# A change to a kernel

A Trainium2 kernel in Tile for eight cores. Each change is traced through the code before it is run; then its result is given, and at the end why.

## The inputs

From the reference program:

~~~python
kernel_name = 'mk_seq_preln_d1_jaxref_r8_d2fe36'
~~~

The reference program's inputs, by name, type and shape, before any split over the cores:

~~~text
L0_attn_x: bfloat16 [32, 256, 128]
L0_attn_norm_weight: bfloat16 [128]
L0_attn_w_qkv: bfloat16 [3072, 128]
L0_attn_w_out: bfloat16 [128, 1024]
L0_attn_persist_mem: bfloat16 [16, 4, 64]
L0_ffn_wf: bfloat16 [128, 128]
L0_ffn_uf: bfloat16 [128, 128]
L0_ffn_bf: bfloat16 [128]
L0_ffn_wi: bfloat16 [128, 128]
L0_ffn_ui: bfloat16 [128, 128]
L0_ffn_bi: bfloat16 [128]
L0_ffn_wc: bfloat16 [128, 128]
L0_ffn_uc: bfloat16 [128, 128]
L0_ffn_bc: bfloat16 [128]
L0_ffn_wo: bfloat16 [128, 128]
L0_ffn_uo: bfloat16 [128, 128]
L0_ffn_bo: bfloat16 [128]
L0_ffn_in_c: bfloat16 [128]
~~~

## The kernel

This version passes the check below. Parts that the changes do not touch are left out, as marked.

~~~python
# ... lines 1 to 7 stand in the diff
F32 = mybir.dt.float32
GROUPS = [list(range(8))]
EPS_LN = 1e-5
EPS_RMS = float(np.finfo(np.float32).eps)
N, DH = 256, 64
NG = 8
def input_shard_spec():
    return {"L0_attn_persist_mem": (("core_a", "core_b", "hbm"), None, None)}
def _rope():
    inv = 1.0 / 10000.0 ** (np.arange(0, DH, 2, dtype=np.float32) / DH)
    fr = np.arange(N, dtype=np.float32)[:, None] * inv[None, :]
    fr = np.repeat(fr, 2, axis=-1)
    sgn = np.where(np.arange(DH) % 2 == 0, -1.0, 1.0)
    cos = np.cos(fr).T
    sin = (np.sin(fr) * sgn).T
    return np.concatenate([np.tile(cos, (2, 2)), np.tile(sin, (2, 2))], 1)
def _consts():
    ident = np.eye(128)
# ... lines 26 to 32 stand in the diff
    kk = np.zeros((128, 2, 32))
    for b in range(4):
        for h in range(2):
            mv[32 * b + 4 * h:32 * b + 4 * h + 4, 2 * b + h] = 1.0
        for j in range(8):
            rep[j, 32 * b + j] = 1.0
    for h in range(2):
        for m in range(4):
            kk[4 * h + m, h, 4 * h + m] = 1.0
    sel = np.zeros((128, 4, 128))
    for g in range(3):
        sel[g, :, 32 * g:32 * g + 32] = 1.0
    one0 = np.zeros((128, 128))
    one0[3, :] = 1.0
# ... lines 47 to 56 stand in the diff
        self.ops, self.banks = [], banks
    def op(self, eng, dur, fn, deps=(), prio=0.0, alloc=(), free=(), lat=0):
# ... lines 59 to 71 stand in the diff
        todo, done = list(self.ops), []
# ... lines 73 to 98 stand in the diff
def kernel(tc, ins, outs):
    nc = tc.nc
    x = ins["L0_attn_x"]
    out = outs[0]
    pid = nc.partition_id()
    rope_d = nc.inline_tensor(_rope().astype(ml_dtypes.bfloat16), name="rope")
    const_np, const2_np = _consts().astype(ml_dtypes.bfloat16), _consts2().astype(ml_dtypes.bfloat16)
    const_d = nc.inline_tensor(const_np, name="consts")
    const2_d = nc.inline_tensor(const2_np, name="consts2")
    class Bank:
        def __init__(self):
            self.first = None
        def mm(self, o, lhsT, rhs, stop=False):
            i = nc.tensor.matmul(o, lhsT=lhsT, rhs=rhs, start=self.first is None, stop=stop, skip_group_check=True)
# ... lines 113 to 119 stand in the diff
        tc.psum_pool(name="big", bufs=6) as pb,
        tc.psum_pool(name="scan", bufs=2) as pscan,
    ):
        B = {}
        T = {}
# ... lines 125 to 130 stand in the diff
        A2 = 1.0 + EPS_RMS
        xl = cp.tile([128, 4, 2, 128], BF, name="xl")
        xlv = x[0:4].rearrange("b (p a) f -> p b a f", a=2)
        cst = cp.tile([128, const_np.shape[1]], BF, name="cst")
        cst2 = cp.tile([128, const2_np.shape[1]], BF, name="cst2")
        nw = cp.tile([128, 1], BF, name="nw")
        nwf = cp.tile([128, 1], F32, name="nwf")
# ... lines 138 to 145 stand in the diff
        fw_names = ["wi", "wf", "wc", "ui", "uf", "uc", "wo", "uo"]
        fraw = cp.tile([128, 8, 128], BF, name="fraw")
        c0 = cp.tile([128, 1], BF, name="c0")
        xres = cp.tile([128, NG, 128], BF, name="xres")
        xrv = x[:, :, :].rearrange("(g t) (r n) f -> r t n g f", t=4, r=8)
        powt = cp.tile([128, 8], F32, name="powt")
        ones_col = cp.tile([128, 1], BF, name="ones_col")
        epst = cp.tile([128, 1], F32, name="epst")
        L = {}
# ... lines 155 to 263 stand in the diff
            bk = Bank()
            pt = take("pm")
            bk.mm(pt[:, 0:64], selrep, pm8[:], stop=True)
            for h in range(2):
                nc.tensor.matmul(pt[64 * h:64 * h + 64, 64:96], lhsT=pm8[:], rhs=selk[:, h], start=False, stop=True, skip_group_check=True, tile_position=(0, 64 * h))
        p1 = op(PE, 200, pm_mm, deps=[L["cst2"], L["pm"]], prio=-40, alloc=["pm"])
        def pm_ev():
            nc.vector.tensor_copy(pmK[:], B["pm"][:, 64:96])
            nc.vector.tensor_tensor(pmV[:], B["pm"][:, 0:64].unsqueeze(1).broadcast_to([128, 8, 64]), mkV.unsqueeze(2).broadcast_to([128, 8, 64]), ALU.mult)
        pm_ok = op(DVE, 700, pm_ev, deps=[p1], prio=-40, free=["pm"])
        woT = cp.tile([128, 8, 128], BF, name="woT")
        def tr8(n, src):
            pt = take(n)[:].bitcast(BF)
            for c in range(8):
                nc.tensor.transpose(pt[:, c * 128:(c + 1) * 128], src[:, c], ident)
        p = op(PE, 500, lambda: tr8("woT", woraw), deps=[L["wo"], L["cst"]], prio=40, alloc=["woT"])
        wo_ok = op(DVE, 600, lambda: nc.vector.tensor_copy(woT[:].rearrange("p c q -> p (c q)"), B["woT"][:].bitcast(BF)), deps=[p], prio=40, free=["woT"])
        fw = cp.tile([128, 3, 128], BF, name="fw")
        fu = cp.tile([128, 2, 3, 128], BF, name="fu")
        fo = cp.tile([128, 2, 128], BF, name="fo")
        bsc = cp.tile([128, 1], F32, name="bsc")
        brT = cp.tile([128, 128], BF, name="brT")
        p = op(PE, 500, lambda: tr8("fr", fraw), deps=[L["fw"], L["cst"]], prio=41, alloc=["fr"])
        def f_ev():
            pt = B["fr"][:].bitcast(BF).rearrange("p (c q) -> p c q", c=8)
            nc.vector.tensor_scalar(fw[:, 0:2], pt[:, 0:2], 0.5, None, ALU.mult)
            nc.vector.tensor_copy(fw[:, 2], pt[:, 2])
            nc.vector.tensor_scalar(fu[:, 0, 0:2], pt[:, 3:5], 0.25, None, ALU.mult)
            nc.vector.tensor_scalar(fu[:, 0, 2], pt[:, 5], 0.5, None, ALU.mult)
            nc.vector.tensor_scalar(fu[:, 1, 0:2], pt[:, 3:5], 0.125, None, ALU.mult)
            nc.vector.tensor_scalar(fu[:, 1, 2], pt[:, 5], 0.25, None, ALU.mult)
            nc.vector.tensor_copy(fo[:, 0], pt[:, 6])
            nc.vector.tensor_scalar(fo[:, 1], pt[:, 7], 0.5, None, ALU.mult)
        f_ok = op(DVE, 1250, f_ev, deps=[p], prio=41, free=["fr"])
        def b_ev():
            nc.vector.memset(bsc[:], 1.0)
            nc.vector.memset(bsc[0:2], 0.5)
            nc.vector.tensor_scalar(brT[:], brow[:], bsc[:, 0:1], None, ALU.mult)
        b_ok = op(DVE, 250, b_ev, deps=[L["fb"], m_init], prio=42)
        send_prev = {"o": gathered[3]}
        H = {}
        def attention(g):
            P = 100.0 * (g + 1)
# ... lines 307 to 315 stand in the diff
                hu = hg[:, u * 512:(u + 1) * 512]
# ... lines 317 to 349 stand in the diff
            for kb in range(2):
                bn = f"v{g}{kb}"
                def vmm(bn=bn, kb=kb):
                    pt = take(bn)
# ... lines 354 to 364 stand in the diff
                t["P1"] = wp.tile([128, 2, 4, 128], BF, name="P1")
            for u in range(3):
                bns = [f"s{g}{u}{hh}" for hh in range(2)]
                def sc(u=u, bns=bns):
                    pts = [take(bn) for bn in bns]
                    bks = [Bank(), Bank()]
                    for hh in range(2):
                        if u < 2:
                            bks[hh].mm(pts[hh][:].rearrange("p (b q) -> p b q", b=2)[:, :, 0:128], ident, maskb.unsqueeze(1).broadcast_to([128, 2, 128]))
                        else:
                            bks[hh].mm(pts[hh][:].rearrange("p (b q) -> p b q", b=4), ident, maskb.unsqueeze(1).broadcast_to([128, 4, 128]))
                    for b in range(2 if u < 2 else 4):
                        for hh in range(2):
                            o = 64 * hh
                            if u < 2:
                                bks[hh].mm(pts[hh][:, b * 256:(b + 1) * 256], t["r", u, 0][o:o + 64, b, 0:128], t["r", u, 1][o:o + 64, b, :], stop=True)
                            else:
                                bks[hh].mm(pts[hh][:, b * 128:(b + 1) * 128], t["r", b // 2, 0][o:o + 64, b % 2, 128:256], t["r", b // 2, 1][o:o + 64, b % 2, 128:256], stop=True)
                mm = op(PE, 550 if u < 2 else 800, sc, deps=[*(rot[u] if u < 2 else rot[0] + rot[1]), H.get(("av", g - 2))], prio=P + 20 + u, alloc=bns)
                H.setdefault(("sc", g), []).append(mm)
# ... lines 385 to 392 left out
            def pmm(bn=bn):
                pt = take(bn)
                for b in range(4):
                    nc.tensor.matmul(pt[32 * b:32 * b + 32, 0:256], lhsT=pmK[:], rhs=t["r", b // 2, 1][:, b % 2, :], start=True, stop=True, tile_position=(0, 32 * b))
            mm = op(PE, 250, pmm, deps=[*rot[0], *rot[1], pm_ok, H.get(("av", g - 2))], prio=P + 23, alloc=[bn])
# ... lines 398 to 405 left out
            for qb in range(2):
                bn = f"o{g}{qb}"
                def av(qb=qb, bn=bn):
# ... lines 409 to 421 left out
                    bpo.mm(po[:], pml, pmV[:].rearrange("p c d -> p (c d)"), stop=True)
                    brs.mm(prs[:, qb * 8:qb * 8 + 8], pml, mkV, stop=True)
                mm = op(PE, 650 if qb == 0 else 900, av, deps=exps[:4] + exps[6:7] + vs[:1] + nrm + [m_init] if qb == 0 else exps + vs + nrm, prio=P + 30 + qb, alloc=[bn, rsb] if qb == 0 else [bn])
                if qb == 0:
                    mm.deps.append((H.get(("tr", g - 2), m_init), 0))
                H["av", g] = mm
                def nr(qb=qb, bn=bn):
                    ri = wp.tile([128, 8], F32, name="ri")
                    nc.vector.reciprocal(ri[:], B[rsb][:, qb * 8:qb * 8 + 8])
                    nc.vector.tensor_tensor(t["O"][:, qb], B[bn][:].rearrange("p (c d) -> p c d", c=8), ri[:].unsqueeze(2).broadcast_to([128, 8, 64]), ALU.mult)
                nrm = [op(DVE, 730, nr, deps=[mm], prio=P + 30 + qb, free=[bn] if qb == 0 else [bn, rsb])]
                t["nrm", qb] = nrm[0]
            bn = f"t{g}"
            evs = []
            for qb in range(2):
                def tr(qb=qb):
                    if qb == 0:
                        take(bn)
                    ptb = B[bn][:].bitcast(BF).rearrange("p (qb b q) -> p qb b q", qb=2, b=4)
                    for b in range(4):
# ... lines 442 to 453 stand in the diff
                CC[g] = (cm, cm.__enter__())
            o_ = op(POOL, 60, opn, deps=[send_prev["o"], *([post_mm[g - 4]] if g >= 4 else [])], prio=-20)
            def snd():
                cc = CC[g][1]
# ... lines 458 to 465 stand in the diff
        post_mm = {}
        def post(g, OTr, arrived):
            P = -10
            bn = f"w{g}"
            t = {}
            def mm():
                pt = take(bn)
                for c in range(8):
                    nc.tensor.matmul(pt[:, 0:128], lhsT=OTr[:, c], rhs=woT[:, c], start=(c == 0), stop=(c == 7))
            o = op(PE, 430, mm, deps=[arrived, wo_ok], prio=P, alloc=[bn])
            post_mm[g] = o
            def a():
                nc.vector.tensor_tensor(x2[:, g], B[bn][:, 0:128], xres[:, g], ALU.add)
                st = wp.tile([128, 6], F32, name="st2")
                t["mv"] = wp.tile([128, 2], F32, name="mv2")
                nc.vector.bn_stats(st[:], x2[:, g])
                nc.vector.bn_aggr(t["mv"][:], st[:])
            o = op(DVE, 600, a, deps=[o, L["xres"]], prio=P, free=[bn])
            def b():
                ve = wp.tile([128, 1], F32, name="ve2")
                nc.gpsimd.tensor_scalar(ve[:], t["mv"][:, 1:2], EPS_LN, None, ALU.add)
                t["rs"] = wp.tile([128, 1], F32, name="rs2")
                nc.gpsimd.tensor_tensor(t["rs"][:], ve[:], powt[:, 0:1], ALU.pow)
            o = op(POOL, 750, b, deps=[o, m_init], prio=P)
            def c():
                t["z"] = wp.tile([128, 128], BF, name="z")
                nc.vector.tensor_scalar(t["z"][:], x2[:, g], t["mv"][:, 0:1], t["rs"][:, 0:1], ALU.subtract, ALU.mult)
            o = op(DVE, 256, c, deps=[o], prio=P)
            bz = f"z{g}"
# ... lines 495 to 500 stand in the diff
            ab = wp.tile([128, 2, 32], BF, name="ab", bufs=3)
            nc.vector.tensor_scalar(ab[:, 0], c0[:, 0:1].broadcast_to([128, 32]), 2.0, None, ALU.mult)
            nc.vector.memset(ab[:, 1], 0.0)
            state["act"], state["ab"] = act, ab
        last = {"ab": op(DVE, 250, scan_init, deps=[L["fb"]], prio=43), "act": None}
        sc_last = {}
        def scan(g, z_ok):
            P = -30
            h = {}
            def pre():
                ps = h["ps"] = pscan.tile([128, 4, 128], F32, name="sc")
                bk = h["bk"] = Bank()
                bk.mm(ps[:].rearrange("p t c -> p (t c)"), brT[:], bsel)
                for k in range(3):
                    bk.mm(ps[:, :, k * 32:(k + 1) * 32], fw[:, k], zT[:, g].rearrange("p (t n) -> p t n", t=4))
            prev = op(PE, 390, pre, deps=[z_ok, f_ok, b_ok, L["cst2"], sc_last.get(g - 2)], prio=P + 1)
            for s in range(4):
                def mm(s=s):
                    for i in range(2):
                        for k in range(3):
                            h["bk"].mm(h["ps"][:, s, k * 32:(k + 1) * 32], fu[:, i, k], state["ab"][:, i], stop=(i == 1))
                m = op(PE, 110, mm, deps=[(last["ab"], 70), prev], prio=P)
                def th(s=s):
                    nc.scalar.activation(state["act"][:, 0:3], h["ps"][:, s, 0:96].rearrange("p (k n) -> p k n", k=3), ACTF.Tanh)
                a = op(ACT, 131, th, deps=[(m, 80), last["act"]], prio=P)
                def v():
                    nab = wp.tile([128, 2, 32], BF, name="ab", bufs=3)
                    act = state["act"]
# ... lines 529 to 568 stand in the diff
~~~

## The check

Each version is built for the chip and then run in the instruction-level simulator with its race detector on. The run must end, and the outputs must be finite and agree with the reference within bounds. A version can fail by a data race, a semaphore race, a deadlock, NaN or inf, wrong values, a read of memory that it has not written, or a refusal by the build. The simulator fills memory that was never written with NaN and refuses most reads of bytes that still belong to an earlier tile. Tile gives a tile its slot at its first write; tiles of one tag take their slots in the order in which the code first writes them, while other ready work may be reordered; a deadlock over slots is found when the kernel is built.

## Change 1, to the kernel above

~~~diff
--- before.py
+++ after.py
@@ -1,7 +1,7 @@
 import numpy as np
 import ml_dtypes
-import concourse.tile as tile
 from concourse import mybir, bass
+from concourse.libnrt import PhysicalAddress, get_dma_mask_from_physical, logical_to_physical_core_id
 ACTF = mybir.ActivationFunctionType
 ALU = mybir.AluOpType
 BF = mybir.dt.bfloat16
@@ -26,7 +26,7 @@
     k = np.arange(128)[:, None]
     q = np.arange(128)[None, :]
     mask = np.where(q >= k, 0.0, -30000.0)
-    return np.concatenate([ident, mask], 1)
+    return np.concatenate([ident, np.eye(128)[np.arange(128) ^ 1], mask], 1)
 def _consts2():
     mv = np.zeros((128, 8))
     rep = np.zeros((128, 128))
@@ -47,10 +47,15 @@
     return np.concatenate([mv, rep, kk.reshape(128, 64), sel.reshape(128, 512), one0], 1)
 class Op:
     def __init__(self, eng, dur, fn, deps, prio, alloc, free, lat):
-        self.eng, self.dur, self.fn, self.prio = eng, dur, fn, prio
+        self.engs = eng if isinstance(eng, dict) else {eng: dur}
+        self.flex = isinstance(eng, dict)
+        self.fn, self.prio = fn, prio
         self.deps = [d if isinstance(d, tuple) else (d, 0) for d in deps if d is not None]
         self.alloc, self.free, self.lat = alloc, free, lat
-        self.start = None
+        self.eng = self.start = self.end = None
+    def trace(self):
+        if self.fn is not None:
+            self.fn(self.eng) if self.flex else self.fn()
 class Plan:
     HOP = 110
     def __init__(self, banks):
@@ -59,13 +64,8 @@
         o = Op(eng, dur, fn, deps, prio, alloc, free, lat)
         self.ops.append(o)
         return o
-    def ready(self, o):
-        t = 0
-        for d, extra in o.deps:
-            if d.start is None:
-                return None
-            t = max(t, d.start + d.dur + d.lat + extra + (self.HOP if d.eng != o.eng else 0))
-        return t
+    def ready(self, o, eng):
+        return max((d.end + d.lat + extra + (self.HOP if d.eng != eng else 0) for d, extra in o.deps), default=0)
     def order(self):
         free_at = {}
         slots = [0] * self.banks
@@ -73,26 +73,28 @@
         while todo:
             best = {}
             for o in todo:
-                r = self.ready(o)
-                if r is None or len(o.alloc) > len(slots):
+                if any(d.start is None for d, _ in o.deps) or len(o.alloc) > len(slots):
                     continue
-                if o.alloc:
-                    r = max(r, sorted(slots)[len(o.alloc) - 1])
-                t = max(r, free_at.get(o.eng, 0))
-                best.setdefault(o.eng, []).append((t, o))
+                bank = sorted(slots)[len(o.alloc) - 1] if o.alloc else 0
+                cand = []
+                for eng, dur in o.engs.items():
+                    t = max(self.ready(o, eng), free_at.get(eng, 0), bank)
+                    cand.append((t + dur, t, eng))
+                _, t, eng = min(cand)
+                best.setdefault(eng, []).append((t, o))
             pick = None
             for eng, c in best.items():
                 t0 = min(t for t, _ in c)
                 t, o = min((c_ for c_ in c if c_[0] <= t0 + 40), key=lambda c_: (c_[1].prio, c_[0]))
                 if pick is None or t < pick[0]:
-                    pick = (t, o)
+                    pick = (t, o, eng)
             assert pick is not None, "no op can run"
-            t, o = pick
-            o.start = t
-            free_at[o.eng] = t + o.dur
+            t, o, eng = pick
+            o.start, o.eng, o.end = t, eng, t + o.engs[eng]
+            free_at[eng] = o.end
             for _ in o.alloc:
                 slots.remove(min(slots))
-            slots += [t + o.dur + self.HOP] * len(o.free)
+            slots += [o.end + self.HOP] * len(o.free)
             todo.remove(o)
             done.append(o)
         return done
@@ -113,7 +115,7 @@
             self.first = self.first or i
             return i
     plan = Plan(6)
-    PE, ACT, DVE, POOL, SP = "PE", "ACT", "DVE", "POOL", "SP"
+    PE, ACT, DVE, POOL, SP, DMAQ = "PE", "ACT", "DVE", "POOL", "SP", "DMAQ"
     with (
         tc.sbuf_pool(name="const", bufs=1) as cp,
         tc.sbuf_pool(name="work", bufs=2) as wp,
@@ -125,6 +127,11 @@
         def take(n):
             B[n] = pb.tile([128, 512], F32, name="bank")
             return B[n]
+        def cpy(eng, o, i):
+            if eng == ACT:
+                nc.scalar.copy(o, i)
+            else:
+                nc.vector.tensor_copy(o, i)
         def dma(o, i, eng=None):
             (eng or nc.sync).dma_start(out=o, in_=i)
         op = plan.op
@@ -138,8 +145,10 @@
         wraw = cp.tile([128, 3, 128], BF, name="wraw")
         wqkv = ins["L0_attn_w_qkv"][:, :].rearrange("(s r p) f -> r p s f", s=3, r=8)
         tab = cp.tile([128, 2, 2, 256], BF, name="tab")
-        xall = cp.tile([128, 4, 2, 128], BF, name="xall")
-        xv = x[:, :, :].rearrange("(j r) (p a) f -> r p j a f", r=8, a=2)
+        xall = cp.tile([128, 3, 2, 128], BF, name="xall")
+        xv = x[4:28].rearrange("(k r) (p a) f -> r p k a f", r=8, a=2)
+        xhalf = cp.tile([128, 128], BF, name="xhalf")
+        xhv = x[28:32].rearrange("b (s p) f -> (b s) p f", s=2)
         pm8 = cp.tile([128, 64], BF, name="pm8")
         woraw = cp.tile([128, 8, 128], BF, name="woraw")
         brow = cp.tile([128, 128], BF, name="brow")
@@ -155,109 +164,128 @@
         m_init = op(POOL, 300, lambda: (
             nc.gpsimd.memset(powt[:], -0.5), nc.gpsimd.memset(ones_col[:], 1.0),
             nc.gpsimd.memset(pm8[:], 0.0), nc.gpsimd.memset(brow[:], 0.0)), prio=-100)
+        warm = cp.tile([128, 512], BF, name="warm")
+        w_init = op(DVE, 150, lambda: nc.vector.memset(warm[:], 0.0), prio=-101)
+        def warm_up():
+            pt = take("warm")
+            for i in range(9):
+                nc.tensor.matmul(pt[:], lhsT=warm[:, 0:128], rhs=warm[:], start=True, stop=True)
+        o = op(PE, 3500, warm_up, deps=[w_init], prio=-101, alloc=["warm"])
+        op(DVE, 10, lambda: nc.vector.tensor_copy(warm[:, 0:1], B["warm"][:, 0:1]), deps=[o], prio=-101, free=["warm"])
         e_init = op(DVE, 30, lambda: nc.vector.memset(epst[:], EPS_LN * EPS_RMS), prio=-100)
-        def load(nm, fn, lat=2100, eng=SP, n=1, deps=()):
-            L[nm] = op(eng, 360 * n, fn, deps=deps, prio=-100 + len(L) * 0.1, lat=lat)
-        load("xl0", lambda: dma(xl[:, 0:2], xlv[:, 0:2]))
-        load("cst", lambda: dma(cst[:], const_d[:, :], nc.scalar), eng=ACT)
-        load("nw", lambda: dma(nw[:], ins["L0_attn_norm_weight"][:].rearrange("(p o) -> p o", o=1), nc.scalar), eng=ACT)
-        load("xl1", lambda: dma(xl[:, 2:4], xlv[:, 2:4], nc.scalar), eng=ACT)
-        load("w", lambda: dma(wraw[:], wqkv[bass.ds(pid, 1)].rearrange("o p s f -> (o p) s f")), lat=2900)
-        load("tab", lambda: dma(tab[:].rearrange("p c b n -> p (c b n)"), rope_d[:, :]), lat=3300)
-        load("xall", lambda: dma(xall[:], xv[bass.ds(pid, 1)].rearrange("o p j a f -> (o p) j a f")), lat=3600)
-        load("cst2", lambda: dma(cst2[:], const2_d[:, :]), lat=3600)
-        load("pm", lambda: dma(pm8[0:8, :], ins["L0_attn_persist_mem"][:, :, :].rearrange("h m d -> (h m) d")), lat=3000, deps=[m_init])
-        load("wo", lambda: dma(woraw[:], ins["L0_attn_w_out"][:, :].rearrange("o (c d) -> o c d", c=8)), lat=3400)
+        def load(nm, fn, size, eng=SP, n=1, deps=()):
+            i = op(eng, 380 * n, fn, deps=deps, prio=-100 + len(L) * 0.1)
+            L[nm] = op(DMAQ, size, None, deps=[(i, 700)], prio=-100 + len(L) * 0.1, lat=900)
+        load("xl0", lambda: dma(xl[:, 0:2], xlv[:, 0:2]), 364)
+        load("cst", lambda: dma(cst[:], const_d[:, :], nc.scalar), 364, eng=ACT)
+        load("nw", lambda: dma(nw[:], ins["L0_attn_norm_weight"][:].rearrange("(p o) -> p o", o=1), nc.scalar), 56, eng=ACT)
+        load("xl1", lambda: dma(xl[:, 2:4], xlv[:, 2:4], nc.scalar), 364, eng=ACT)
+        op(SP, 950, None, prio=-99.85)
+        load("w", lambda: dma(wraw[:], wqkv[bass.ds(pid, 1)].rearrange("o p s f -> (o p) s f")), 546)
+        load("tab", lambda: dma(tab[:].rearrange("p c b n -> p (c b n)"), rope_d[:, :]), 760)
+        load("xall", lambda: dma(xall[:], xv[bass.ds(pid, 1)].rearrange("o p k a f -> (o p) k a f")), 600)
+        load("xhalf", lambda: dma(xhalf[:], xhv[bass.ds(pid, 1)].rearrange("o p f -> (o p) f")), 182)
+        load("cst2", lambda: dma(cst2[:], const2_d[:, :]), 650)
+        load("pm", lambda: dma(pm8[0:8, :], ins["L0_attn_persist_mem"][:, :, :].rearrange("h m d -> (h m) d")), 10, deps=[m_init])
+        load("wo", lambda: dma(woraw[:], ins["L0_attn_w_out"][:, :].rearrange("o (c d) -> o c d", c=8)), 794)
         def ld_f():
             for i, nm in enumerate(fw_names):
                 dma(fraw[:, i], ins["L0_ffn_" + nm][:, :])
-        load("fw", ld_f, n=8)
+        load("fw", ld_f, 1400, n=8)
         def ld_b():
             for nm, k in {"bi": 0, "bf": 1, "bc": 2, "bo": 3}.items():
                 dma(brow[k:k + 1, :], ins["L0_ffn_" + nm][:].rearrange("(o m) -> o m", o=1))
             dma(c0[:], ins["L0_ffn_in_c"][:].rearrange("(p o) -> p o", o=1))
-        load("fb", ld_b, n=5, deps=[m_init])
+        load("fb", ld_b, 100, n=5, deps=[m_init])
         def ld_x():
             for t in range(4):
                 dma(xres[32 * t:32 * t + 32], xrv[bass.ds(pid, 1), t].rearrange("o n g f -> (o n) g f"))
-        load("xres", ld_x, n=4)
+        load("xres", ld_x, 1460, n=4)
         ident = cst[:, 0:128]
-        maskb = cst[:, 128:256]
+        perm = cst[:, 128:256]
+        maskb = cst[:, 256:384]
         mkV = cst2[:, 0:8]
         selrep = cst2[:, 8:136]
         selk = cst2[:, 136:200].rearrange("p (h c) -> p h c", h=2)
         bsel = cst2[:, 200:712]
         one0 = cst2[:, 712:840]
         hl = cp.tile([128, 4, 256], BF, name="hl")
-        hall = [cp.tile([128, 8, 256], BF, name=f"hall{k}") for k in range(4)]
+        hall = [cp.tile([128, 8, 256 if k < 3 else 128], BF, name=f"hall{k}") for k in range(4)]
         CC = {}
         cvt = op(DVE, 70, lambda: nc.vector.tensor_copy(nwf[:], nw[:]), deps=[L["nw"]], prio=-50)
         def open_gather():
             cm = tc.collective(replica_groups=GROUPS, shared_outs=[h[:] for h in hall], sems=4)
             CC["g"] = (cm, cm.__enter__())
         og = op(POOL, 60, open_gather, prio=-90)
-        def ln1(tag, src, k, load_op, dst, prio, sqrt_on_act, after=()):
-            nb = len(k)
-            st = cp.tile([128, nb, 2, 6], F32, name="st" + tag)
-            mv = cp.tile([128, nb, 2, 2], F32, name="mv" + tag)
-            rs = cp.tile([128, nb, 2], F32, name="rs" + tag)
-            h = cp.tile([128, nb, 2, 128], BF, name="h" + tag)
+        def ln1(tag, tiles, dsts, load_op, prio, sqrt_on_act, after=()):
+            n = len(tiles)
+            st = cp.tile([128, n, 6], F32, name="st" + tag)
+            mv = cp.tile([128, n, 2], F32, name="mv" + tag)
+            rs = cp.tile([128, n], F32, name="rs" + tag)
+            h = cp.tile([128, n, 128], BF, name="h" + tag)
             def stats():
-                for j, kk in enumerate(k):
-                    for a in range(2):
-                        nc.vector.bn_stats(st[:, j, a], src[:, kk, a])
-                for j, kk in enumerate(k):
-                    for a in range(2):
-                        nc.vector.bn_aggr(mv[:, j, a], st[:, j, a])
-            s = op(DVE, nb * 2 * 277, stats, deps=[load_op, *after], prio=prio)
+                for j in range(n):
+                    nc.vector.bn_stats(st[:, j], tiles[j])
+                for j in range(n):
+                    nc.vector.bn_aggr(mv[:, j], st[:, j])
+            s = op(DVE, n * 277, stats, deps=[*load_op, *after], prio=prio)
             if sqrt_on_act:
-                q = op(ACT, 250, lambda: nc.scalar.activation(rs[:], mv[:, :, :, 1], ACTF.Sqrt, scale=A2, bias=epst[:, 0:1]), deps=[s, e_init], prio=prio)
-                r = op(DVE, 80, lambda: nc.vector.reciprocal(rs[:].rearrange("p j a -> p (j a)"), rs[:].rearrange("p j a -> p (j a)")), deps=[q], prio=prio)
+                q = op(ACT, 230, lambda: nc.scalar.activation(rs[:], mv[:, :, 1], ACTF.Sqrt, scale=A2, bias=epst[:, 0:1]), deps=[s, e_init], prio=prio)
+                r = op(DVE, 80, lambda: nc.vector.reciprocal(rs[:], rs[:]), deps=[q], prio=prio)
             else:
                 def rsq():
-                    nc.gpsimd.tensor_scalar(rs[:], mv[:, :, :, 1], A2, EPS_LN * EPS_RMS, ALU.mult, ALU.add)
-                    nc.gpsimd.tensor_tensor(rs[:].rearrange("p j a -> p (j a)"), rs[:].rearrange("p j a -> p (j a)"), powt[:, 0:2 * nb], ALU.pow)
-                r = op(POOL, 900, rsq, deps=[s, m_init], prio=prio)
-            hs = []
-            for j, kk in enumerate(k):
-                for a in range(2):
-                    def ap(j=j, kk=kk, a=a, e=nc.vector):
-                        e.tensor_scalar(h[:, j, a], src[:, kk, a], mv[:, j, a, 0:1], rs[:, j, a:a + 1], ALU.subtract, ALU.mult)
-                    if sqrt_on_act and a == 1:
-                        hs.append(op(POOL, 330, lambda ap=ap: ap(e=nc.gpsimd), deps=[r], prio=prio))
+                    nc.gpsimd.tensor_scalar(rs[:], mv[:, :, 1], A2, EPS_LN * EPS_RMS, ALU.mult, ALU.add)
+                    nc.gpsimd.tensor_tensor(rs[:], rs[:], powt[:, 0:n], ALU.pow)
+                r = op(POOL, 820 + 100 * n, rsq, deps=[s, m_init], prio=prio)
+            out_ops = []
+            for d, (dst, j0, nt, ev_prio) in enumerate(dsts):
+                hs = []
+                for j in range(j0, j0 + nt):
+                    def ap(e, j=j):
+                        (nc.vector if e == DVE else nc.gpsimd).tensor_scalar(h[:, j], tiles[j], mv[:, j, 0:1], rs[:, j:j + 1], ALU.subtract, ALU.mult)
+                    hs.append(op({DVE: 225, POOL: 330}, 0, ap, deps=[r], prio=prio))
+                bn = f"ln{tag}{d}"
+                def tr(bn=bn, j0=j0, nt=nt):
+                    pt = take(bn)[:].bitcast(BF)
+                    for j in range(nt):
+                        nc.tensor.transpose(pt[:, j * 128:(j + 1) * 128], h[:, j0 + j], ident)
+                t = op(PE, nt * 60, tr, deps=[*hs, L["cst"]], prio=prio, alloc=[bn])
+                def ev(bn=bn, nt=nt, dst=dst):
+                    pt = B[bn][:].bitcast(BF)[:, 0:nt * 128]
+                    if nt == 1:
+                        nc.scalar.activation(dst, pt, ACTF.Copy, scale=nwf[:, 0:1])
                     else:
-                        hs.append(op(DVE, 225, ap, deps=[r], prio=prio))
-            def tr():
-                pt = take("ln" + tag)[:].bitcast(BF)[:, 0:nb * 256].rearrange("p (j a c) -> p j a c", j=nb, a=2)
-                for j in range(nb):
-                    for a in range(2):
-                        nc.tensor.transpose(pt[:, j, a], h[:, j, a], ident)
-            t = op(PE, nb * 2 * 107, tr, deps=[*hs, L["cst"]], prio=prio, alloc=["ln" + tag])
-            def ev():
-                for j in range(nb):
-                    pt = B["ln" + tag][:].bitcast(BF)[:, j * 256:(j + 1) * 256].rearrange("p (a c) -> p c a", a=2)
-                    nc.scalar.activation(dst[:, j].rearrange("p (c a) -> p c a", a=2), pt, ACTF.Copy, scale=nwf[:, 0:1])
-            return op(ACT, nb * 265, ev, deps=[t, cvt], prio=prio, free=["ln" + tag])
-        hl_ready = [ln1("l0", xl, (0, 1), L["xl0"], hl[:, 0:2], -60, True),
-                    ln1("l1", xl, (2, 3), L["xl1"], hl[:, 2:4], -59, True)]
+                        pt = pt.rearrange("p (b a c) -> p b a c", a=2, c=128)
+                        for b in range(nt // 2):
+                            nc.scalar.activation(dst[:, b], pt[:, b].rearrange("p a c -> p c a"), ACTF.Copy, scale=nwf[:, 0:1])
+                out_ops.append(op(ACT, nt * 133, ev, deps=[t, cvt], prio=ev_prio, free=[bn]))
+            return out_ops
+        def four(v):
+            return v.rearrange("p b (c a) -> p b c a", a=2)
+        hl_ready = ln1("l0", [xl[:, b, a] for b in (0, 1) for a in range(2)], [(four(hl[:, 0:2]), 0, 4, -60)], [L["xl0"]], -60, True)
+        hl_ready += ln1("l1", [xl[:, b, a] for b in (2, 3) for a in range(2)], [(four(hl[:, 2:4]), 0, 4, -59)], [L["xl1"]], -59, True)
+        hTs = [cp.tile([128, 1, 256], BF, name=f"hT{k}") for k in range(3)] + [cp.tile([128, 128], BF, name="hT3")]
+        done = ln1("k0", [xall[:, 0, a] for a in range(2)], [(four(hTs[0]), 0, 2, -58)], [L["xall"]], -58, False)
+        done += ln1("k1", [xall[:, k, a] for k in (1, 2) for a in range(2)] + [xhalf[:]],
+                    [(four(hTs[1]), 0, 2, 110), (four(hTs[2]), 2, 2, 160), (hTs[3][:], 4, 1, 170)], [L["xall"], L["xhalf"]], 105, False, after=[done[0]])
         gathered = []
-        hTs = [cp.tile([128, 1, 256], BF, name=f"hT{k}") for k in range(4)]
         for k in range(4):
-            r = ln1(f"k{k}", xall, (k,), L["xall"], hTs[k], -58 + k, False, after=[hl_ready[1]] if k == 0 else [])
             def send(k=k):
                 cc = CC["g"][1]
-                inc = cc.remote_dma_broadcast_einops(hall[k][:], hTs[k][:, 0], remote_sem=cc.sems[k], repeat="R p f -> S p R f")
+                inc = cc.remote_dma_broadcast_einops(hall[k][:], hTs[k][:, 0] if k < 3 else hTs[3][:], remote_sem=cc.sems[k], repeat="R p f -> S p R f")
                 cc.wait_inc(cc.sems[k], inc, acquire=[hall[k][:]])
                 if k == 3:
                     CC["g"][0].__exit__(None, None, None)
-            gathered.append(op(POOL, 150, send, deps=[r, (og, 2500)], prio=-58 + k, lat=3600))
-        wT = cp.tile([128, 3, 128], BF, name="wT")
+            P = (-58, 115, 165, 175)[k]
+            o = op(POOL, 150, send, deps=[done[k], (og, 2500), *gathered[-1:]], prio=P)
+            gathered.append(op(DMAQ, 1456 if k < 3 else 728, None, deps=[(o, 300)], prio=P, lat=1300))
+        wT = cp.tile([128, 5, 128], BF, name="wT")
         def w_tr():
             pt = take("wT")[:].bitcast(BF)
-            for i, s in enumerate((1, 0, 2)):
-                nc.tensor.transpose(pt[:, i * 128:(i + 1) * 128], wraw[:, s], ident)
+            for i, (s, m) in enumerate(((1, ident), (0, ident), (2, ident), (1, perm), (0, perm))):
+                nc.tensor.transpose(pt[:, i * 128:(i + 1) * 128], wraw[:, s], m)
         wt = op(PE, 330, w_tr, deps=[L["w"], L["cst"]], prio=-57, alloc=["wT"])
-        w_ok = op(ACT, 370, lambda: nc.scalar.copy(wT[:].rearrange("p c q -> p (c q)"), B["wT"][:].bitcast(BF)[:, 0:384]), deps=[wt], prio=-57, free=["wT"])
+        w_ok = op(ACT, 580, lambda: nc.scalar.copy(wT[:].rearrange("p c q -> p (c q)"), B["wT"][:].bitcast(BF)[:, 0:640]), deps=[wt], prio=-57, free=["wT"])
         pmK = cp.tile([128, 32], BF, name="pmK")
         pmV = cp.tile([128, 8, 64], BF, name="pmV")
         def pm_mm():
@@ -307,9 +335,12 @@
             if g == 0:
                 hg = hl[:].rearrange("p b n -> p (b n)")
                 src = hl_ready
+            elif g < 7:
+                hg = hall[(g - 1) // 2][:, 4 * ((g - 1) % 2):4 * ((g - 1) % 2) + 4, :].rearrange("p b n -> p (b n)")
+                src = [gathered[(g - 1) // 2]] * 2
             else:
-                hg = hall[g // 2][:, 4 * (g % 2):4 * (g % 2) + 4, :].rearrange("p b n -> p (b n)")
-                src = [gathered[g // 2]] * 2
+                hg = hall[3][:].rearrange("p b n -> p (b n)")
+                src = [gathered[3]] * 2
             t = {}
             rot = []
             for u in range(2):
@@ -317,33 +348,37 @@
                 def new_qk(u=u):
                     t["qk", u] = wp.tile([128, 2, 2, 512], BF, name="qk", bufs=3)
                 es = []
-                for i in range(2):
+                for i in range(2 if g else 4):
                     bn = f"p{g}{u}{i}"
-                    mm = op(PE, 213, lambda bn=bn, i=i, hu=hu: nc.tensor.matmul(take(bn)[:], lhsT=wT[:, i], rhs=hu, start=True, stop=True),
-                            deps=[src[u], w_ok, *H.get(("mul", 2 * g + u - 3), [])], prio=P + u, alloc=[bn])
-                    def ev(bn=bn, i=i, u=u, new=new_qk):
+                    mm = op(PE, 213, lambda bn=bn, i=i, hu=hu: nc.tensor.matmul(take(bn)[:], lhsT=wT[:, i if i < 2 else i + 1], rhs=hu, start=True, stop=True),
+                            deps=[src[u], w_ok, *H.get(("mul", 2 * g + u - 3), [])], prio=P + u + i * 0.01, alloc=[bn])
+                    def ev(e, bn=bn, i=i, u=u, new=new_qk):
                         if i == 0:
                             new()
-                        nc.scalar.copy(t["qk", u][:, 0, i], B[bn][:])
-                    es.append(op(ACT, 478, ev, deps=[mm, *es], prio=P + u, free=[bn]))
+                        cpy(e, t["qk", u][:, i // 2, i % 2], B[bn][:])
+                    es.append(op({ACT: 478, DVE: 598}, 0, ev, deps=[mm, *es[:1]], prio=P + u, free=[bn]))
                 def swap(u=u):
                     v = t["qk", u][:].rearrange("(p two) s i n -> two p s (i n)", two=2)
                     dma(v[0, :, 1], v[1, :, 0])
                     dma(v[1, :, 1], v[0, :, 0])
-                sw = op(SP, 720, swap, deps=es, prio=P + u, lat=2300)
+                if g:
+                    sw = op(SP, 760, swap, deps=es, prio=P + u)
+                    sw = [op(DMAQ, 728, None, deps=[(sw, 500)], prio=P + u, lat=900)]
+                else:
+                    sw = es
                 sums = []
                 for i in range(2):
                     def mul(u=u, i=i):
                         m = wp.tile([128, 2, 512], BF, name=f"m{i}", bufs=3)
                         t["m", u, i] = m
                         nc.vector.tensor_tensor(m[:], t["qk", u][:, :, i], tab[:].rearrange("p c b n -> p c (b n)"), ALU.mult)
-                    ml = op(DVE, 602, mul, deps=[sw, L["tab"], H.get(("add", 2 * g + u - 3, i))], prio=P + 10 + u)
+                    ml = op(DVE, 602, mul, deps=[*sw, L["tab"], H.get(("add", 2 * g + u - 3, i))], prio=P + 10 + u)
                     H.setdefault(("mul", 2 * g + u), []).append(ml)
-                    def add(u=u, i=i):
+                    def add(e, u=u, i=i):
                         r = wp.tile([128, 2, 256], BF, name=f"r{i}", bufs=4)
                         t["r", u, i] = r
-                        nc.gpsimd.tensor_tensor(r[:].rearrange("p b n -> p (b n)"), t["m", u, i][:, 0], t["m", u, i][:, 1], ALU.add)
-                    sums.append(op(POOL, 1105, add, deps=[ml, *H.get(("sc", g - 2), [])], prio=P + 12 + u))
+                        (nc.vector if e == DVE else nc.gpsimd).tensor_tensor(r[:].rearrange("p b n -> p (b n)"), t["m", u, i][:, 0], t["m", u, i][:, 1], ALU.add)
+                    sums.append(op({POOL: 1105, DVE: 335}, 0, add, deps=[ml, *H.get(("sc", g - 2), [])], prio=P + 12 + u))
                     H["add", 2 * g + u, i] = sums[-1]
                 rot.append(sums)
             vs = []
@@ -354,11 +389,11 @@
                     for b in range(4):
                         nc.tensor.matmul(pt[:, b * 128:(b + 1) * 128], lhsT=hg[:, b * 256 + kb * 128:b * 256 + kb * 128 + 128], rhs=wT[:, 2], start=True, stop=True)
                 mm = op(PE, 213, vmm, deps=[*src, w_ok, H.get(("av", g - 2))], prio=P + 5, alloc=[bn])
-                def vev(bn=bn, kb=kb):
+                def vev(e, bn=bn, kb=kb):
                     if kb == 0:
                         t["V"] = wp.tile([128, 2, 4, 128], BF, name="V")
-                    nc.scalar.copy(t["V"][:, kb].rearrange("p b d -> p (b d)"), B[bn][:])
-                vs.append(op(ACT, 478, vev, deps=[mm, *vs], prio=P + 18, free=[bn]))
+                    cpy(e, t["V"][:, kb].rearrange("p b d -> p (b d)"), B[bn][:])
+                vs.append(op({ACT: 478, DVE: 598}, 0, vev, deps=[mm, *vs], prio=P + 18, free=[bn]))
             exps = []
             def new_p():
                 t["P0"] = wp.tile([128, 2, 2, 2, 256], BF, name="P0")
@@ -442,12 +477,12 @@
                         nc.tensor.transpose(ptb[:, qb, b], t["O"][:, qb, 2 * b:2 * b + 2].rearrange("p c d -> p (c d)"), ident)
                 mm = op(PE, 230, tr, deps=[t["nrm", qb]] + evs, prio=P + 33 + qb, alloc=[bn] if qb == 0 else [])
                 H["tr", g] = mm
-                def tev(qb=qb):
+                def tev(e, qb=qb):
                     if qb == 0:
                         t["OTs"] = wp.tile([128, 8, 4, 32], BF, name="OTs")
                     ptb = B[bn][:].bitcast(BF).rearrange("p (qb b q) -> p qb b q", qb=2, b=4)
-                    nc.vector.tensor_copy(t["OTs"][:, 4 * qb:4 * qb + 4], ptb[:, qb].rearrange("p b (s n) -> p s b n", s=4))
-                evs.append(op(DVE, 335, tev, deps=[mm, H.get(("snd", g - 2))], prio=P + 33 + qb, free=[bn] if qb else []))
+                    cpy(e, t["OTs"][:, 4 * qb:4 * qb + 4], ptb[:, qb].rearrange("p b (s n) -> p s b n", s=4))
+                evs.append(op({DVE: 335, ACT: 478}, 0, tev, deps=[mm, H.get(("snd", g - 2))], prio=P + 33 + qb, free=[bn] if qb else []))
             OTr = cp.tile([128, 8, 128], BF, name=f"OTr{g % 4}")
             def opn():
                 cm = tc.collective(replica_groups=GROUPS, shared_outs=[OTr[:]], sems=1)
@@ -458,8 +493,8 @@
                 inc = cc.remote_dma_broadcast_einops(OTr[:], t["OTs"][:].rearrange("p s b n -> p s (b n)"), remote_sem=cc.sems[0], rearrange="R p S f -> S p R f")
                 cc.wait_inc(cc.sems[0], inc, acquire=[OTr[:]])
                 CC[g][0].__exit__(None, None, None)
-            send_prev["o"] = op(POOL, 150, snd, deps=[*evs, (o_, 2200)], prio=-20, lat=3300)
-            H["snd", g] = send_prev["o"]
+            o = H["snd", g] = op(POOL, 150, snd, deps=[*evs, (o_, 2200)], prio=-20)
+            send_prev["o"] = op(DMAQ, 728, None, deps=[(o, 700)], prio=-20, lat=1000)
             return OTr, send_prev["o"]
         zT = cp.tile([128, NG, 128], BF, name="zT")
         x2 = cp.tile([128, NG, 128], F32, name="x2")
@@ -495,6 +530,7 @@
             o = op(PE, 60, lambda: nc.tensor.transpose(take(bz)[:].bitcast(BF)[:, 0:128], t["z"][:], ident), deps=[o], prio=P, alloc=[bz])
             return op(DVE, 131, lambda: nc.vector.tensor_copy(zT[:, g], B[bz][:].bitcast(BF)[:, 0:128]), deps=[o], prio=P, free=[bz])
         state = {}
+        cfx = cp.tile([128, 4, 32], BF, name="cfx")
         def scan_init():
             act = wp.tile([128, 4, 32], BF, name="act", bufs=3)
             nc.vector.tensor_scalar(act[:, 3], c0[:, 0:1].broadcast_to([128, 32]), 2.0, None, ALU.mult)
@@ -529,40 +565,64 @@
                     nc.vector.scalar_tensor_tensor(nab[:], act[:, 0:2], 1.0, act[:, 2:4], ALU.add, ALU.mult)
                     state["ab"] = nab
                 last["ab"] = op(DVE, 135, v, deps=[(a, 70)], prio=P)
-                def w():
+                def w(fin=(g == NG - 1 and s == 3)):
                     nab = state["ab"]
+                    if fin:
+                        nc.vector.scalar_tensor_tensor(cfx[:], nab[:, 1:2].broadcast_to([128, 4, 32]), 0.5, nab[:, 0:1].broadcast_to([128, 4, 32]), ALU.mult, ALU.add)
+                        return
                     nact = wp.tile([128, 4, 32], BF, name="act", bufs=3)
                     nc.vector.scalar_tensor_tensor(nact[:, 3], nab[:, 1], 0.5, nab[:, 0], ALU.mult, ALU.add)
                     state["act"] = nact
                 last["act"] = op(DVE, 102, w, deps=[(last["ab"], 40)], prio=P)
                 sc_last[g] = a
+        z_ok = []
         for g in range(NG):
             r_, arr = attention(g)
-            scan(g, post(g, r_, arr))
+            z_ok.append(post(g, r_, arr))
+            scan(g, z_ok[g])
+        gd = nc.dram_tensor("gathered_out", [32, 256, 128], BF)
+        gv = gd[:, :, :].rearrange("(c g t) (r n) f -> c r t n g f", c=4, g=2, r=8)
+        fin = [cp.tile([128, 2, 128], BF, name=f"fin{c}") for c in range(4)]
+        fbk = [Bank(), Bank()]
+        def f_pre(i):
+            pt = take(f"f{i}")
+            fbk[i].mm(pt[:].rearrange("p (g f) -> p g f", g=4), one0, brT[:].unsqueeze(1).broadcast_to([128, 4, 128]))
+        def f_z(g):
+            fbk[g // 4].mm(B[f"f{g // 4}"][:, (g % 4) * 128:(g % 4 + 1) * 128], zT[:, g], fo[:, 0])
+        pre = []
+        for i in range(2):
+            pre.append(op(PE, 213, lambda i=i: f_pre(i), deps=[H["av", NG - 1], f_ok, b_ok, *pre], prio=900, alloc=[f"f{i}"]))
+        zs = [op(PE, 60, lambda g=g: f_z(g), deps=[pre[g // 4], z_ok[g], f_ok], prio=900) for g in range(NG)]
+        def open_out():
+            cm = tc.collective(replica_groups=GROUPS, shared_outs=[gd[:, :, :]], sems=4)
+            CC["o"] = (cm, cm.__enter__())
+        oo = op(POOL, 60, open_out, deps=[send_prev["o"]], prio=-20)
+        fin_ops = []
+        for i in range(2):
+            m = op(PE, 213, lambda i=i: fbk[i].mm(B[f"f{i}"][:].rearrange("p (g f) -> p g f", g=4), cfx[:].rearrange("p t n -> p (t n)"),
+                                                  fo[:, 1:2].broadcast_to([128, 4, 128]), stop=True),
+                   deps=[(last["act"], 70), *zs[4 * i:4 * i + 4]], prio=0)
+            for c in (2 * i, 2 * i + 1):
+                ths = {}
+                def th(c=c, ths=ths):
+                    ths["t"] = wp.tile([128, 256], BF, name="th", bufs=4)
+                    nc.scalar.activation(ths["t"][:], B[f"f{c // 2}"][:, (c % 2) * 256:(c % 2 + 1) * 256], ACTF.Tanh)
+                a = op(ACT, 264, th, deps=[m], prio=c, free=[f"f{i}"] if c % 2 else [])
+                def add(c=c, ths=ths):
+                    nc.vector.tensor_tensor(fin[c][:].rearrange("p g f -> p (g f)"), ths["t"][:], x2[:, 2 * c:2 * c + 2].rearrange("p g f -> p (g f)"), ALU.add)
+                fin_ops.append(op(DVE, 330, add, deps=[a], prio=c))
+        def gather_out():
+            cc = CC["o"][1]
+            for arm in tc.SwitchCoreId([mybir.EngineType.Pool]):
+                rank = arm.logical % 8
+                root = PhysicalAddress.from_phys(logical_to_physical_core_id(arm.logical - rank, arm.node_id_4 & 1, trn_type="TRN2"))
+                mask = get_dma_mask_from_physical(arm.pa.phys, root.phys)
+                for c in range(4):
+                    cc.remote_dma(gv[c, rank], fin[c][:], remote_sem=cc.sems[c], pid=root.pnc, routing_id=root.rid, dma_engine_mask=mask)
+            CC["o"][0].__exit__(None, None, None)
+        go = op(POOL, 150, gather_out, deps=[*fin_ops, oo], prio=0)
         with tc.manual_schedule():
             for o in plan.order():
-                o.fn()
-            cf = state["act"][:, 3]
-            cfx = cp.tile([128, 4, 32], BF, name="cfx")
-            nc.vector.tensor_copy(cfx[:], cf.unsqueeze(1).broadcast_to([128, 4, 32]))
-            ov = out[:, :, :].rearrange("(c g t) (s n) f -> c t n s g f", c=4, g=2, s=8)
+                o.trace()
             for c in range(4):
-                pt = take(f"f{c}")
-                bk = Bank()
-                for i in range(2):
-                    o_ = pt[:, i * 128:(i + 1) * 128]
-                    bk.mm(o_, one0, brT[:])
-                    bk.mm(o_, zT[:, 2 * c + i], fo[:, 0])
-                for i in range(2):
-                    bk.mm(pt[:, i * 128:(i + 1) * 128], cfx[:].rearrange("p t n -> p (t n)"), fo[:, 1], stop=True)
-                th = wp.tile([128, 256], BF, name="th")
-                nc.scalar.activation(th[:], pt[:, 0:256], ACTF.Tanh)
-                fin = cp.tile([128, 256], BF, name=f"fin{c}")
-                nc.vector.tensor_tensor(fin[:], th[:], x2[:, 2 * c:2 * c + 2].rearrange("p g f -> p (g f)"), ALU.add)
-                ev = cp.tile([128, 8, 2, 128], BF, name=f"ev{c}")
-                with tc.collective(replica_groups=GROUPS, shared_outs=[ev[:]], sems=1) as cc:
-                    inc = cc.remote_dma_broadcast_einops(ev[:].rearrange("p s g f -> p s (g f)"), fin[:], remote_sem=cc.sems[0], repeat="R p f -> S p R f")
-                    cc.wait_inc(cc.sems[0], inc, acquire=[ev[:]])
-                for t in range(4):
-                    for g in range(2):
-                        (nc.sync if t % 2 else nc.scalar).dma_start(out=ov[c, t, :, :, g], in_=ev[32 * t:32 * t + 32, :, g])
+                nc.sync.dma_start(out=out[8 * c:8 * c + 8], in_=gd[8 * c:8 * c + 8])
~~~

### Trace

1. The hunks, in order.
- Imports: `tile` goes, `PhysicalAddress`, `get_dma_mask_from_physical` and `logical_to_physical_core_id` arrive.
- `_consts` gains a pair-swapped identity: 256 columns become 384.
- `Op`/`Plan`: an op may list several engines, the planner picks one, and `o.trace()` passes it on.
- `DMAQ` and `cpy` are added.
- `xall` becomes [128,3,2,128] and `xhalf` [128,128] is added; `warm` and nine warm-up matmuls use one bank.
- `load` is split into an issue op and a `DMAQ` op; `maskb` moves to 256:384.
- `hall[3]` becomes [128,8,128]; `ln1` takes lists of tiles; `hTs[3]` is [128,128]; sends are chained.
- `wT` grows from 3 to 5 blocks. Group 0 forms swapped q,k by matmul, without the swap DMA.
- Copies and adds may run on either of two engines. `cfx` is written in the last scan step.
- The tail is replaced: `gd` in DRAM, PSUM banks `f0`/`f1`, `fin[c]`, a `remote_dma` to a root core, four sems, and `out` copied from `gd`.

2. Planner. `best` skips an op while any dependency has `start is None`, so `d.end` is set when `ready` reads it. `fn=None` ops are skipped in `trace`. A flexible op gets `self.fn(self.eng)`: `ap(e, j=j)`, `ev(e, ...)`, `add(e, ...)`, `vev(e, ...)` and `tev(e, ...)` all take it. GpSimd is offered only to `ap` and the rotary `add`, whose operands `tiles[j]`, `h` and `t["m"]` are SBUF tiles. The PSUM copies offer only ACT and DVE. This closes.

3. Input split. `x[4:28]` with `(k r)`, r=8, gives k=3, so rank r holds batches 4+r, 12+r and 20+r. `x[28:32]` with `(b s)` gives eight halves of 128 rows. For g=1, `hall[0]` rows 0..3 are batches 4..7; g=2 has 8..11; g=6 has `hall[2]` rows 4..7, batches 24..27. For g=7, `hall[3]` flattened is 8·128=1024 columns, column 256b+128s+p, the same layout as the other groups. Does k=3 send the right shape? `hTs[3][:]` is [128,128] against [128,8,128] with R=8, which agrees.

4. `ln1`. For k1 there are n=5 tiles, destinations at j0=0, 2, 4 with 2, 2 and 1 tiles. `powt[:, 0:n]` reads 5 of 8 columns, written by `m_init`. The transpose uses at most four blocks, 512 bf16, of a bank of 1024 bf16. `pt.rearrange("p (b a c) -> ...")` with nt=2 gives b=1, and `dst[:, b]` is [128,128,2]. These match. `four(hTs[0])` calls `rearrange` on a tile without `[:]`; whether a tile object offers that is in no printed line, so nothing rests on it.

5. Rotary for group 0. `w_tr` order is (1,id), (0,id), (2,id), (1,perm), (0,perm). The Trainium skill's TensorE page gives a transpose as `in.T @ identity`; with `perm`, column j receives row j^1. For i=2,3 the matmul uses `wT[:, 3]` and `wT[:, 4]`, stored in `t["qk", u][:, 1, 0]` and `[:, 1, 1]`. That is what the swap DMA put there for other groups. The 640 bf16 fit the bank. V stays at `wT[:, 2]`. The suspicion of a shifted index closes.

6. Warm-up. `warm` is zeroed by DVE before the matmuls, each `start=True`, N=512 fp32, one bank. DVE reads column 0 of it afterwards and frees it. Tile orders the memset, the matmuls and the copy. Harmless.

7. Final projection. `cfx` is filled when `g == NG - 1 and s == 3`; it reads both halves of the last `nab`, so it holds 0.5·nab[1]+nab[0], as `act[:, 3]` did. `f_pre(0)` is first in bank `f0` and starts it at 512 columns; `f_z(0..3)` add to columns 0..511 in blocks of 128; the last matmul adds `fo[:, 1]` four times. Could a second start clear the bits? `Bank.first` is set by `f_pre`, so `start` is False later. Chunk c reads columns (c%2)·256 of `f{c//2}`: c=0 has groups 0 and 1, c=3 has groups 6 and 7. The bank is freed after the odd chunk's tanh. `th` has four slots for four chunks. This closes.

8. Gather addressing. `gv` is `c r t n g f` with sizes 4,8,4,32,2,128. `gv[c, rank]` is [4,32,2,128], and `fin[c][:]` is [128,2,128]. Both have 32768 elements in the order (t n) g f. The rank counts differ; whether `remote_dma` accepts that is not in the printed lines, an open build risk. Batch 8c+4g+t and row 32·rank+n agree with `xrv`.

9. Who writes the `gd` that is read? `root` is computed from `arm.logical - rank`, so all eight cores send to rank 0 with `pid=root.pnc`. Each of the four sems on the root is raised by eight senders. Which line waits? The earlier collectives all have `cc.wait_inc(cc.sems[...], inc, acquire=[...])`, in `send` and `snd`; the removed tail had `cc.wait_inc(cc.sems[0], inc, acquire=[ev[:]])`. The new `gather_out` calls `cc.remote_dma(..., remote_sem=cc.sems[c], ...)` four times in each arm and then `CC["o"][0].__exit__(None, None, None)`. No `wait_inc` on any `cc.sems[c]` of this collective is printed, and nothing acquires `gd`.

10. Does something else order it? The next lines are `nc.sync.dma_start(out=out[8 * c:8 * c + 8], in_=gd[8 * c:8 * c + 8])`. Program order gives at most an edge from the local Pool instructions. The DMA page of the Trainium skill says that only the full completion semaphore shows that data has landed, and nothing orders DMAs across engines. A local edge says nothing of core 7's write into core 0's `gd`. An implicit wait inside `__exit__` is conceivable, but the explicit waits in `send` and `snd` speak against it. On the root the read of `gd` and seven peers' writes are therefore unordered.

11. Non-root cores. They also copy `gd` to `out`, yet no arm writes a non-root `gd`, as every send names `root.pnc`. If `gd` is private to each core, those copies move NaN. Whether their outputs are compared is not printed. This is a second fault behind the same lines.

12. Weighing. The front half is consistent; `perm`, `hall[3]` and `fin` trace correctly. The tail drops the wait that goes with the removed block: remote writes into `gd` and the SP reads of it have no order. With the race detector on, that should be met as a data race on DRAM. Unwritten `gd` on the other cores and a refusal over the 4-D destination rank behind it. The forecast is a data race.

Verdict before the run: it fails with a data race (chance of passing: 21 in 100).

### Result

The version produced NaN or inf.

~~~text
concourse.bass_interp.WorkerFailure: Worker process crashed during simulation: 1 (exit code 1), 2 (exit code 1), 4 (exit code 1), 5 (exit code 1), 6 (exit code 1), 7 (exit code 1), 8 (exit code 1)
Worker 1 raised bass_rust.NonfiniteError: gathered_out has 262144 nan elements, 100%
(The other workers' errors are in this exception's `raised`, and on stderr.)
~~~

## Trying a fix

Worker 1's 262144 NaN elements are 8·256·128, one `gd[8 * c:8 * c + 8]` read with nothing written in it. Every core's `out` needs all ranks' chunks, so each `fin[c]` is broadcast and awaited, which also supplies the wait missing in step 9.

~~~diff
--- before.py
+++ after.py
@@ -581,6 +581,6 @@
             z_ok.append(post(g, r_, arr))
             scan(g, z_ok[g])
-        gd = nc.dram_tensor("gathered_out", [32, 256, 128], BF)
-        gv = gd[:, :, :].rearrange("(c g t) (r n) f -> c r t n g f", c=4, g=2, r=8)
+        ov = out[:, :, :].rearrange("(c g t) (s n) f -> c t n s g f", c=4, g=2, s=8)
+        ev = [cp.tile([128, 8, 2, 128], BF, name=f"ev{c}") for c in range(4)]
         fin = [cp.tile([128, 2, 128], BF, name=f"fin{c}") for c in range(4)]
         fbk = [Bank(), Bank()]
@@ -595,5 +595,5 @@
         zs = [op(PE, 60, lambda g=g: f_z(g), deps=[pre[g // 4], z_ok[g], f_ok], prio=900) for g in range(NG)]
         def open_out():
-            cm = tc.collective(replica_groups=GROUPS, shared_outs=[gd[:, :, :]], sems=4)
+            cm = tc.collective(replica_groups=GROUPS, shared_outs=[e[:] for e in ev], sems=4)
             CC["o"] = (cm, cm.__enter__())
         oo = op(POOL, 60, open_out, deps=[send_prev["o"]], prio=-20)
@@ -614,10 +614,7 @@
         def gather_out():
             cc = CC["o"][1]
-            for arm in tc.SwitchCoreId([mybir.EngineType.Pool]):
-                rank = arm.logical % 8
-                root = PhysicalAddress.from_phys(logical_to_physical_core_id(arm.logical - rank, arm.node_id_4 & 1, trn_type="TRN2"))
-                mask = get_dma_mask_from_physical(arm.pa.phys, root.phys)
-                for c in range(4):
-                    cc.remote_dma(gv[c, rank], fin[c][:], remote_sem=cc.sems[c], pid=root.pnc, routing_id=root.rid, dma_engine_mask=mask)
+            for c in range(4):
+                inc = cc.remote_dma_broadcast_einops(ev[c][:].rearrange("p s g f -> p s (g f)"), fin[c][:].rearrange("p g f -> p (g f)"), remote_sem=cc.sems[c], repeat="R p f -> S p R f")
+                cc.wait_inc(cc.sems[c], inc, acquire=[ev[c][:]])
             CC["o"][0].__exit__(None, None, None)
         go = op(POOL, 150, gather_out, deps=[*fin_ops, oo], prio=0)
@@ -626,3 +623,5 @@
                 o.trace()
             for c in range(4):
-                nc.sync.dma_start(out=out[8 * c:8 * c + 8], in_=gd[8 * c:8 * c + 8])
+                for t in range(4):
+                    for g in range(2):
+                        (nc.sync if t % 2 else nc.scalar).dma_start(out=ov[c, t, :, :, g], in_=ev[c][32 * t:32 * t + 32, :, g])
~~~

Each core receives all eight slices of every chunk, and the output copies wait through `acquire`. The call forms are those of the removed tail, with four sems in one collective as for `hall`. The four `ev` tiles take 16 KiB per partition, as they did before. Remaining risks are a fault that the NaN hid, in the values of the new PSUM projection or in a race around the reshaped gathers. The trace found neither, so passing is likely. Chance of passing: 84 in 100.

The patched version passed the check.

The run confirms that the patched version, not run on a chip, fills what it reads and waits for it. It cures both faults but gives up the gather to one root through `gd` and `remote_dma`: every core again receives and writes everything. "Every core's `out` needs all ranks' chunks" is unproven: no printed line says which cores' outputs count, and step 11 left that open. The missing wait was not tested alone.

## Why change 1 failed

The deciding rules are settled facts. `cc.wait_inc` executes nothing by default: it declares a count, and this core's later reads and writes of its `acquire=` buffers wait for that. A push fills only the memory of the core it names. Before the change, every core received a broadcast into its own `ev` and acquired it.

On a chip the non-root copies would deliver whatever bytes their `gd` held. The root's copy may read `gd` before the peers' data lands, which is real harm (not run).

The trace in hindsight. Step 11 reached one of the two causes: "no arm writes a non-root `gd`, as every send names `root.pnc`". The error is in step 12, which ranked that below the race. Step 11 let the matter hang on whether non-root outputs are compared, but the simulator objects when such bytes are read as NaN, before any comparison. The non-root cores do this on every schedule; `pid=root.pnc` beside the unconditional `in_=gd[8 * c:8 * c + 8]` showed it.

Step 10 left open a wait inside `__exit__`; the settled facts know only announced counts, and `gather_out` announces none. Step 9's missing wait is real, and the patched version supplies one.

Step 8's doubt about `gv[c, rank]` of [4,32,2,128] against [128,2,128] was no build refusal: the failing version reached simulation with that line, which the patched version drops. Step 4's open question about `four(hTs[0])` is answered in the same way.

To carry over. When a broadcast to all cores becomes a gather to one root, check for every later read of the gathered buffer which cores execute it and whether that core's copy is written. On the root, check that a declared count with `acquire=` covers the read.
